# A change to a kernel

A Trainium2 kernel in raw Bass. Each change is traced through the code before it is run; then its result is given, and at the end why.

## The inputs

The reference program's inputs, by name, type and shape:

~~~text
x: float32 [8, 256, 256]
ctx_1024: float32 [8, 120, 256]
L0_ffn_w1_w: float32 [1024, 256]
L0_ffn_w1_s: float32 [1024]
L0_ffn_w2_w: float32 [1024, 256]
L0_ffn_w2_s: float32 [1024]
L0_ffn_h1_w: float32 [1024, 1024]
L0_ffn_h1_s: float32 [1024]
L0_ffn_h2_w: float32 [1024, 1024]
L0_ffn_h2_s: float32 [1024]
L0_ffn_w3_w: float32 [256, 1024]
L0_ffn_w3_s: float32 [256]
~~~

## The kernel

This version passes the check below. Lines that stand in the diff are not repeated here, as marked.

~~~python
import concourse.bass as bass
from concourse import mybir
from contextlib import ExitStack
NB = 8
TB = 256
D = 256
S = 120
F = 1024
# ... lines 9 to 14 stand in the diff
    ALU, ACT = mybir.AluOpType, mybir.ActivationFunctionType
    AX = mybir.AxisListType
    ctx = ExitStack()
    with ctx:
        def sb(name, shape, dt, where=ctx):
# ... lines 20 to 178 stand in the diff
                    if m < 8:
                        eng.wait_ge(s_mm[0], 2 * g + 1)
                        if g >= 2:
                            eng.wait_ge(s_hp, g - 1)
                        eng.activation(SL[:, g % 2, :], P[bank(t, 2 * m)][:, :], ACT.Silu,
                                       scale=sc[:, m:m + 1]).then_inc(s_sl, 1)
                    if m >= 1:
# ... lines 186 to 277 stand in the diff
                    if m < 8:
                        p = P[bank(t, 2 * m + 1)]
                        eng.wait_ge(s_mm[0], 2 * g + 2)
                        eng.wait_ge(s_sl, g + 1)
                        eng.scalar_tensor_tensor(out=p[:, :], in0=p[:, :], scalar=sc[:, 8 + m:9 + m], in1=SL[:, g % 2, :],
                                                 op0=ALU.mult, op1=ALU.mult).then_inc(s_hp, 1)
                    if m >= 1:
                        g -= 1
                        eng.wait_ge(s_hp, g + 1)
# ... lines 287 to 295 stand in the diff
                    eng.tensor_tensor(dst[1][:, m, :], p[:, :], dst[0][:, m, :].bitcast(f32),
                                      ALU.subtract).then_inc(s_a1[n], 1)
            def layer4(t):
                for half in range(2):
                    i = 2 * t + half
                    p = P[bank(t, 32 + half)]
                    if i == 0:
                        eng.wait_ge(s_s3, 16)
                    eng.wait_ge(s_mm[3], i + 1)
                    for j in range(2):
                        last = eng.tensor_tensor(SL[:, half, j * D:(j + 1) * D], p[:, j * D:(j + 1) * D], s3b[:, :], ALU.mult)
                    last.then_inc(s_y, 1)
# ... lines 308 to 389 stand in the diff
                if k < 16:
                    if k % 2 == 0:
                        eng.wait_ge(s_sl, 8 * tt + k // 2 + 1)
                    else:
                        eng.wait_ge(s_a1[0], 8 * tt + k // 2 + 1)
                elif k < 24:
                    eng.wait_ge(s_a1[1], 8 * tt + k - 16 + 1)
                elif k < 32:
# ... lines 398 to 426 stand in the diff
                        for k in range(8):
# ... lines 428 to 455 stand in the diff
    import numpy as np
    import concourse.bacc as bacc
    from concourse.bass_utils import run_bass_kernel_spmd
    def by_input(w):
        w = np.asarray(w)
        return w.T.reshape(-1, 128, w.shape[0]).transpose(1, 0, 2)
    c = np.asarray(ctx_1024)
    arrays = {
        "x": np.asarray(x).reshape(NB * TB, D),
        "ctx_tok": c.transpose(1, 0, 2),
        "ctx_feat": c.reshape(NB, S, 2, 128).transpose(3, 2, 0, 1),
        "w1": by_input(L0_ffn_w1_w), "w2": by_input(L0_ffn_w2_w),
        "h1": by_input(L0_ffn_h1_w), "h2": by_input(L0_ffn_h2_w),
        "w3": by_input(L0_ffn_w3_w),
        "cols": np.concatenate([np.asarray(s).reshape(8, 128).T for s in
                                (L0_ffn_w1_s, L0_ffn_w2_s, L0_ffn_h1_s, L0_ffn_h2_s)], axis=1),
        "s3": np.asarray(L0_ffn_w3_s).reshape(1, D),
    }
    nc = bacc.Bacc("TRN2", target_bir_lowering=False, num_devices=1)
    given, args = {}, []
    for name in _INS:
        a = np.ascontiguousarray(arrays[name])
        given[f"in_{name}"] = a
        args.append(nc.dram_tensor(f"in_{name}", a.shape, mybir.dt.from_np(a.dtype), kind="ExternalInput").ap())
    args.append(nc.dram_tensor("out", (NB * TB, D), mybir.dt.float32, kind="ExternalOutput").ap())
    xattn_ffn(nc, *args)
    r = run_bass_kernel_spmd(nc, [given], core_ids=[0])
    return r.results[0]["out"].reshape(NB, TB, D)
~~~

## The check

Each version is built for the chip and then run in the instruction-level simulator with its race detector on. The run must end, and the outputs must be finite and agree with the reference within bounds. A version can fail by a data race, a semaphore race, a deadlock, NaN or inf, wrong values, a read of memory that it has not written, or a refusal by the build. The simulator fills memory that was never written with NaN and refuses most reads of bytes that still belong to an earlier tile.

## Change 1, to the kernel above

~~~diff
--- before.py
+++ after.py
@@ -9,6 +9,11 @@
 NT = 4
 TT = 512
 EPS = 1e-5
+SETS = [(0, 3), (3, 6), (6, 8)]
+LOADS = [("w1", 0, 2), ("w2", 0, 2), ("h1", 0, 4), ("h1", 4, 4), ("h2", 0, 4), ("h2", 4, 4), ("w3", 0, 8)]
+CHECKS = [(n, k0, k, 1) for n, k0, nk in LOADS[:6] for k in range(k0, k0 + nk)] + [("w3", 0, 0, 4), ("w3", 0, 4, 4)]
+NC = len(CHECKS)
+FLAGS = [(0, 0, 4), (6, 4, 8), (7, 8, 12), (6, 0, NC)]
 def xattn_ffn(nc, x, ctx_tok, ctx_feat, w1, w2, h1, h2, w3, cols, s3, out):
     f32, f32r, u16, i32 = mybir.dt.float32, mybir.dt.float32r, mybir.dt.uint16, mybir.dt.int32
     bf16 = mybir.dt.bfloat16
@@ -20,159 +25,163 @@
             return where.enter_context(nc.sbuf_tensor(name, shape, dt))
         def sem(name):
             return ctx.enter_context(nc.semaphore(name))
-        raw = {n: nc.dram_tensor(f"raw_{n}", list(w.shape), f32, kind="Internal").ap()
-               for n, w in (("w1", w1), ("w2", w2), ("h1", h1), ("h2", h2), ("w3", w3))}
-        W1 = sb("W1", [128, 2, F], f32r)
-        W2 = sb("W2", [128, 2, F], f32r)
-        H1 = sb("H1", [128, 8, F], f32r)
-        H2 = sb("H2", [128, 8, F], f32r)
-        W3 = sb("W3", [128, 8, D], f32r)
+        shapes = {"w1": [128, 2, F], "w2": [128, 2, F], "h1": [128, 8, F], "h2": [128, 8, F], "w3": [128, 8, D]}
+        raw = {n: nc.dram_tensor(f"raw_{n}", sh, f32, kind="Internal").ap() for n, sh in shapes.items()}
+        short = {n: sb(f"{n}_r", sh, f32r) for n, sh in shapes.items()}
+        full = {n: w[:, :, :].bitcast(f32) for n, w in short.items()}
+        dram = {"w1": w1, "w2": w2, "h1": h1, "h2": h2, "w3": w3}
         xs = sb("xs", [128, 16, D], f32)
-        X = [sb(f"X{i}", [128, 2, 2048], f32r) for i in range(2)]
+        X = [sb(f"X{i}", [128, 2, TT], f32r) for i in range(2)]
         A = [sb(f"A{i}", [128, 8, TT], f32r) for i in range(2)]
+        B = [sb(f"B{i}", [128, 8, TT], f32r) for i in range(2)]
+        ct = sb("ct", [S, 2, D], f32)
+        cf = sb("cf", [128, 2, 2, S], f32)
+        xn = sb("xn", [128, 2, 2, D], f32)
+        xt = sb("xt", [128, 2, 2, TB], f32)
+        gl = sb("gl", [S, 2, TB], f32)
+        hh = sb("hh", [S, 2, TB], f32)
+        SL = sb("SL", [128, 2, TT], f32)
+        junk = sb("junk", [128, 1024], bf16)
         ident = sb("ident", [128, 128], f32)
         ones = sb("ones", [128, 1], f32)
         mhalf = sb("mhalf", [128, 2], f32)
         sc = sb("sc", [128, 32], f32)
         s3b = sb("s3b", [128, D], f32)
         st = sb("st", [128, 2, 2, 6], f32)
-        mv = sb("mv", [128, 32, 2], f32)
-        rs = sb("rs", [128, 32], f32)
-        fl = sb("fl", [128, 22], f32)
-        fs = sb("fs", [1, 22], f32)
-        ft = sb("ft", [1, 5], f32)
-        SL = sb("SL", [128, 2, TT], f32)
-        junk = SL[:, :, :].rearrange("p a t -> p (a t)").bitcast(bf16)[:, 0:1024]
-        early = ExitStack()
-        with early:
-            ct = sb("ct", [S, NB, D], f32, early)
-            cf = sb("cf", [128, 2, NB, S], f32, early)
-            xn = sb("xn", [128, 2, 2, D], f32, early)
-            xm = sb("xm", [128, 2, 2, D], f32, early)
-            xt = sb("xt", [128, 2, 2, TB], f32, early)
-            gl = sb("gl", [S, 2, TB], f32, early)
-            hh = sb("hh", [S, 2, TB], f32, early)
-        B = [sb(f"B{i}", [128, 8, TT], f32r) for i in range(2)]
+        mv = sb("mv", [128, 2, 2, 2], f32)
+        rs = sb("rs", [128, 2, 2], f32)
+        fl = sb("fl", [128, NC], f32)
+        ft = sb("ft", [1, 4], f32)
         P = [ctx.enter_context(nc.psum_tensor(f"P{i}", [128, 512], f32)) for i in range(8)]
         s_x = [sem(f"s_in{b}") for b in range(NB)]
-        s_ct, s_cf, s_sc, s_s3 = sem("s_ct"), sem("s_cf"), sem("s_sc"), sem("s_s3")
-        s_id, s_one, s_mh = sem("s_id"), sem("s_one"), sem("s_mh")
-        s_st, s_ag, s_rs, s_xn = sem("s_st"), sem("s_ag"), sem("s_rs"), sem("s_xn")
-        s_st2, s_ag2, s_rs2, s_xn2 = sem("s_st2"), sem("s_ag2"), sem("s_rs2"), sem("s_xn2")
-        s_ve = sem("s_ve")
-        s_t, s_xt, s_s, s_gl, s_h, s_o, s_x2 = (sem(n) for n in ("s_t", "s_xt", "s_s", "s_gl", "s_h", "s_o", "s_x2"))
-        s_t2, s_X0, s_X1 = sem("s_t2"), sem("s_X0"), sem("s_X1")
-        s_fl = sem("s_fl")
-        s_fp, s_fc, s_ft = sem("s_fp"), sem("s_fc"), sem("s_ft")
+        s_c = [sem(f"s_c{t}") for t in range(NT)]
+        s_sc, s_s3 = sem("s_sc"), sem("s_s3")
+        s_raw = {(n, k): sem(f"s_raw_{n}_{k}") for n, k, _ in LOADS}
+        s_w = {(n, k): sem(f"s_{n}_{k}") for n, k, _ in LOADS}
+        s_id, s_one, s_mh, s_ve = sem("s_id"), sem("s_one"), sem("s_mh"), sem("s_ve")
+        s_st = [sem("s_st1"), sem("s_st2")]
+        s_mv = [sem("s_mv1"), sem("s_mv2")]
+        s_rs = [sem("s_rs1"), sem("s_rs2")]
+        s_xn = [sem("s_xn1"), sem("s_xn2")]
+        s_tr = [sem("s_tr1"), sem("s_tr2")]
+        s_xt, s_gl, s_X0 = sem("s_xt"), sem("s_gl"), sem("s_X0")
+        s_s, s_o = sem("s_s"), sem("s_o")
+        s_h, s_x2, s_X1 = sem("s_h"), sem("s_x2"), sem("s_X1")
+        s_fl, s_fv, s_fp, s_ft = sem("s_fl"), sem("s_fv"), sem("s_fp"), sem("s_ft")
         s_mm = [sem(f"s_mm{n}") for n in (1, 2, 3, 4)]
         s_sl, s_hp = sem("s_sl"), sem("s_hp")
         s_a0 = [sem(f"s_a0{n}") for n in (1, 2, 3)]
         s_gp = [None, sem("s_gp2"), sem("s_gp3")]
         s_a1 = [sem(f"s_a1{n}") for n in (1, 2, 3)]
         s_y, s_y2, s_out = sem("s_y"), sem("s_y2"), sem("s_out")
-        loads = [("w1", 0, 2), ("w2", 0, 2), ("h1", 0, 4), ("h1", 4, 4), ("h2", 0, 4), ("h2", 4, 4), ("w3", 0, 8)]
-        dram = {"w1": w1, "w2": w2, "h1": h1, "h2": h2, "w3": w3}
-        tile = {"w1": W1, "w2": W2, "h1": H1, "h2": H2, "w3": W3}
-        s_raw = [sem(f"s_raw{i}") for i in range(len(loads))]
-        s_w = [sem(f"s_w{i}") for i in range(len(loads))]
-        checks = [(i, n, k) for i, (n, k0, nk) in enumerate(loads) if n != "w3" for k in range(k0, k0 + nk)]
-        checks += [(6, "w3", 0), (6, "w3", 4)]
-        NCK = {"w1": 4, "h1": 12, "h2": 20, "w3": 22}
-        def bank(t, i):
-            return (34 * t + i) % 8
-        block = ctx.enter_context(nc.Block())
         x_v = x.rearrange("(b j p) d -> b p j d", j=2, p=128)
         out_v = out.rearrange("(b j p) d -> b p j d", j=2, p=128)
+        def bank(t, i):
+            return (34 * t + i) % 6
+        def side(b):
+            if b == 1:
+                return P[4], P[5], P[4], P[5]
+            return (P[7], P[6], P[7], P[6]) if b % 2 else (P[6], P[7], P[6], P[7])
+        def arrived(eng, n, k):
+            eng.wait_ge(s_w[n, k], 16)
+        block = ctx.enter_context(nc.Block())
         @block.sync
         def _(eng):
-            def hop1(i):
-                n, k0, nk = loads[i]
-                eng.dma_start(raw[n][:, k0:k0 + nk, :], dram[n][:, k0:k0 + nk, :]).then_inc(s_raw[i], 16)
-            def hop2(i):
-                n, k0, nk = loads[i]
-                eng.wait_ge(s_raw[i], 16)
-                eng.dma_start(tile[n][:, k0:k0 + nk, :].bitcast(f32), raw[n][:, k0:k0 + nk, :]).then_inc(s_w[i], 16)
             def load_x(b):
                 eng.dma_start(xs[:, 2 * b:2 * b + 2, :], x_v[b]).then_inc(s_x[b], 16)
+            def load_c(t):
+                if t:
+                    eng.wait_ge(s_o, 2 * t)
+                eng.dma_start(cf[:, :, :, :], ctx_feat[:, :, 2 * t:2 * t + 2, :]).then_inc(s_c[t], 16)
+                eng.dma_start(ct[:, :, :], ctx_tok[:, 2 * t:2 * t + 2, :]).then_inc(s_c[t], 16)
+            def copy_w(i):
+                n, k, nk = LOADS[i]
+                eng.dma_start(raw[n][:, k:k + nk, :], dram[n][:, k:k + nk, :]).then_inc(s_raw[n, k], 16)
+            def load_w(i):
+                n, k, nk = LOADS[i]
+                eng.wait_ge(s_raw[n, k], 16)
+                eng.dma_start(full[n][:, k:k + nk, :], raw[n][:, k:k + nk, :]).then_inc(s_w[n, k], 16)
             load_x(0)
+            load_c(0)
             load_x(1)
-            eng.dma_start(cf[:, :, :, :], ctx_feat).then_inc(s_cf, 16)
-            eng.dma_start(ct[:, :, :], ctx_tok).then_inc(s_ct, 16)
+            copy_w(0)
+            copy_w(1)
+            load_w(0)
+            load_w(1)
+            eng.dma_start(sc[:, :], cols).then_inc(s_sc, 16)
+            copy_w(2)
+            copy_w(3)
+            load_w(2)
+            load_w(3)
             load_x(2)
             load_x(3)
-            eng.dma_start(sc[:, :], cols).then_inc(s_sc, 16)
+            load_c(1)
+            copy_w(4)
+            for i in range(4, len(LOADS)):
+                if i + 1 < len(LOADS):
+                    copy_w(i + 1)
+                load_w(i)
             eng.dma_start(s3b[:, :], s3.broadcast_to([128, D])).then_inc(s_s3, 16)
-            hop1(0)
-            hop1(1)
             for b in range(4, NB):
                 load_x(b)
-            hop2(0)
-            hop1(2)
-            hop2(1)
-            for i in range(2, len(loads)):
-                if i + 1 < len(loads):
-                    hop1(i + 1)
-                hop2(i)
             for t in range(NT):
+                if 2 <= t + 1 < NT:
+                    load_c(t + 1)
                 for half in range(2):
                     eng.wait_ge(s_y2, 2 * t + half + 1)
                     eng.dma_start(out_v[2 * t + half], xs[:, 4 * t + 2 * half:4 * t + 2 * half + 2, :]).then_inc(s_out, 16)
             eng.wait_ge(s_out, 16 * 2 * NT)
         @block.gpsimd
         def _(eng):
+            eng.memset(mhalf[:, :], -0.5).then_inc(s_mh, 1)
             eng.memset(ident[:, :], 0.0).then_inc(s_id, 1)
             eng.wait_ge(s_id, 1)
             eng.affine_select(out=ident[:, :], in_=ident[:, :], compare_op=ALU.not_equal, fill=1.0,
                               base=0, pattern=[[-1, 128]], channel_multiplier=1).then_inc(s_id, 1)
             eng.memset(ones[:, :], 1.0).then_inc(s_one, 1)
-            eng.memset(mhalf[:, :], -0.5).then_inc(s_mh, 1)
             eng.wait_ge(s_mh, 1)
+            def rstd(norm, b, n):
+                eng.wait_ge(s_mv[norm], b + 1)
+                eng.tensor_scalar(rs[:, norm, :], mv[:, norm, :, 1], EPS, None, ALU.add).then_inc(s_ve, 1)
+                eng.wait_ge(s_ve, n)
+                eng.tensor_tensor(rs[:, norm, :], rs[:, norm, :], mhalf[:, :], ALU.pow).then_inc(s_rs[norm], 1)
             n = 0
-            def rstd(at, s_in, v_in, s_done):
-                nonlocal n
-                eng.wait_ge(s_in, v_in)
-                eng.tensor_scalar(rs[:, at:at + 2], mv[:, at:at + 2, 1], EPS, None, ALU.add).then_inc(s_ve, 1)
-                n += 1
-                eng.wait_ge(s_ve, n)
-                eng.tensor_tensor(rs[:, at:at + 2], rs[:, at:at + 2], mhalf[:, :], ALU.pow).then_inc(s_done, 1)
-            rstd(0, s_ag, 1, s_rs)
-            for b in range(NB):
-                if b + 1 < NB:
-                    rstd(2 * b + 2, s_ag, b + 2, s_rs)
-                rstd(16 + 2 * b, s_ag2, b + 1, s_rs2)
+            for b in range(0, NB, 2):
+                for norm in range(2):
+                    for i in range(2):
+                        n += 1
+                        rstd(norm, b + i, n)
         @block.scalar
         def _(eng):
-            def check(c):
-                i, n, k = checks[c]
-                eng.wait_ge(s_w[i], 16)
-                low = tile[n][:, :, :].bitcast(u16)
-                src = low[:, k, 0::2] if n != "w3" else low[:, k:k + 4, 0::2]
-                dst = junk if n != "w3" else junk.rearrange("p (k o) -> p k o", k=4)
-                if c:
-                    eng.wait_ge(s_fl, c)
-                eng.activation(dst, src, ACT.Copy, accum_out=fl[:, c:c + 1]).then_inc(s_fl, 1)
-            def attend(b):
-                eng.wait_ge(s_t, b + 1)
+            checked = [0]
+            def check(many):
+                for _ in range(many):
+                    c = checked[0]
+                    n, k0, k, nk = CHECKS[c]
+                    arrived(eng, n, k0)
+                    if c:
+                        eng.wait_ge(s_fl, c if c < 12 else c - 2)
+                    eng.activation(junk[:, :].rearrange("p (k o) -> p k o", k=nk),
+                                   full[n].bitcast(u16)[:, k:k + nk, 0::2],
+                                   ACT.Copy, accum_out=fl[:, c:c + 1]).then_inc(s_fl, 1)
+                    checked[0] += 1
+            def copy_t(b):
+                eng.wait_ge(s_tr[0], b + 1)
                 if b >= 2:
                     eng.wait_ge(s_s, b - 1)
-                eng.activation(xt[:, b % 2, :, :], P[4 * (b % 2)][:, :].rearrange("p (c t) -> p c t", c=2),
+                eng.activation(xt[:, b % 2, :, :], side(b)[0][:, :].rearrange("p (c t) -> p c t", c=2),
                                ACT.Copy).then_inc(s_xt, 1)
+            def act_s(b):
                 eng.wait_ge(s_s, b + 1)
                 if b >= 2:
                     eng.wait_ge(s_h, b - 1)
-                eng.activation(gl[:, b % 2, :], P[4 * (b % 2) + 1][0:S, 0:TB], ACT.Gelu_apprx_tanh).then_inc(s_gl, 1)
+                eng.activation(gl[:, b % 2, :], side(b)[1][0:S, 0:TB], ACT.Gelu_apprx_tanh).then_inc(s_gl, 1)
             def first(b):
-                eng.wait_ge(s_t2, b + 1)
-                eng.activation(X[0][:, :, b * TB:(b + 1) * TB], P[4 * (b % 2) + 3][:, :].rearrange("p (c t) -> p c t", c=2),
+                eng.wait_ge(s_tr[1], b + 1)
+                if b >= 2 and b % 2 == 0:
+                    eng.wait_ge(s_mm[0], 16 * (b // 2))
+                eng.activation(X[0][:, :, (b % 2) * TB:(b % 2 + 1) * TB], side(b)[3][:, :].rearrange("p (c t) -> p c t", c=2),
                                ACT.Copy).then_inc(s_X0, 1)
-            for b in range(NB):
-                attend(b)
-                if b >= 1:
-                    first(b - 1)
-            first(NB - 1)
-            for c in range(22):
-                check(c)
-            eng.wait_ge(s_sc, 16)
             def layer1(t):
                 for m in range(9):
                     g = 8 * t + m
@@ -186,92 +195,101 @@
                         g -= 1
                         eng.wait_ge(s_hp, g + 1)
                         eng.activation(A[0][:, m - 1, :], P[bank(t, 2 * m - 1)][:, :], ACT.Copy).then_inc(s_a0[0], 1)
-            def layer(t, n):
+                    if t == 0 and m in (4, 5, 6, 7):
+                        check(1)
+            def layer(t, q):
+                n, (m0, m1) = 1 + q // 3, SETS[q % 3]
                 dst = (B, A)[n - 1]
-                for m in range(8):
+                for m in range(m0, m1):
                     p = P[bank(t, 8 + 8 * n + m)]
                     eng.wait_ge(s_mm[n], 8 * t + m + 1)
+                    if n == 2 and m == 0:
+                        eng.wait_ge(s_mm[1], 8 * t + 8)
                     eng.activation(dst[0][:, m, :], p[:, :], ACT.Gelu, scale=sc[:, 8 + 8 * n + m:9 + 8 * n + m]).then_inc(s_a0[n], 1)
                     eng.activation(p[:, :], p[:, :], ACT.Gelu, scale=sc[:, 8 + 8 * n + m:9 + 8 * n + m]).then_inc(s_gp[n], 1)
+            copy_t(0)
+            act_s(0)
+            copy_t(1)
+            act_s(1)
+            first(0)
+            check(4)
+            first(1)
+            eng.wait_ge(s_sc, 16)
             for t in range(NT):
                 if t:
                     eng.wait_ge(s_mm[3], 2 * t)
                     eng.wait_ge(s_y2, 2 * t)
                 layer1(t)
                 if t == 0:
-                    eng.wait_ge(s_X1, NB)
-                    eng.wait_ge(s_fl, 22)
-                layer(t, 1)
-                eng.wait_ge(s_mm[1], 8 * t + 8)
-                layer(t, 2)
+                    check(2)
+                for q in range(6):
+                    if q:
+                        layer(t, q - 1)
+                    if t + 1 < NT:
+                        b = 2 * t + 2
+                        if q == 0:
+                            copy_t(b)
+                            act_s(b)
+                        if q == 1:
+                            copy_t(b + 1)
+                            act_s(b + 1)
+                        if q == 2:
+                            first(b)
+                        if q == 3:
+                            first(b + 1)
+                    if t == 0 and q == 0:
+                        checked[0] = 12
+                    if t == 0 and q < 2:
+                        check(5)
+                layer(t, 5)
         @block.vector
         def _(eng):
-            def norm(src, at, b, dst, sems, first_norm):
-                s_1, s_2, s_r, s_n = sems
+            def stats(norm, b):
+                if norm == 0:
+                    eng.wait_ge(s_x[b], 16)
                 for j in range(2):
-                    eng.bn_stats(st[:, 0 if first_norm else 1, j, :], src[:, 2 * b + j, :]).then_inc(s_1, 1)
-                eng.wait_ge(s_1, 2 * b + 2)
+                    eng.bn_stats(st[:, norm, j, :], xs[:, 2 * b + j, :]).then_inc(s_st[norm], 1)
+                eng.wait_ge(s_st[norm], 2 * b + 2)
+                if b:
+                    eng.wait_ge(s_rs[norm], b)
                 for j in range(2):
-                    last = eng.bn_aggr(mv[:, at + j, :], st[:, 0 if first_norm else 1, j, :])
-                last.then_inc(s_2, 1)
-            def scale(src, at, b, dst, sems):
-                s_1, s_2, s_r, s_n = sems
-                eng.wait_ge(s_2, b + 1)
-                eng.wait_ge(s_r, b + 1)
+                    last = eng.bn_aggr(mv[:, norm, j, :], st[:, norm, j, :])
+                last.then_inc(s_mv[norm], 1)
+            def scale(norm, b):
+                if norm == 0 and b >= 2:
+                    eng.wait_ge(s_tr[1], b - 1)
+                eng.wait_ge(s_mv[norm], b + 1)
+                eng.wait_ge(s_rs[norm], b + 1)
+                if norm == 1:
+                    eng.wait_ge(s_tr[0], b + 1)
                 for j in range(2):
-                    last = eng.tensor_scalar(dst[:, b % 2, j, :], src[:, 2 * b + j, :], mv[:, at + j, 0:1],
-                                             rs[:, at + j:at + j + 1], ALU.subtract, ALU.mult)
-                last.then_inc(s_n, 1)
-            one = (s_st, s_ag, s_rs, s_xn)
-            two = (s_st2, s_ag2, s_rs2, s_xn2)
-            def norm1(b):
-                eng.wait_ge(s_x[b], 16)
-                norm(xs, 2 * b, b, xn, one, True)
-            def scale1(b):
-                if b >= 2:
-                    eng.wait_ge(s_t, b - 1)
-                scale(xs, 2 * b, b, xn, one)
+                    last = eng.tensor_scalar(xn[:, b % 2, j, :], xs[:, 2 * b + j, :], mv[:, norm, j, 0:1],
+                                             rs[:, norm, j:j + 1], ALU.subtract, ALU.mult)
+                last.then_inc(s_xn[norm], 1)
             def gate(b):
                 eng.wait_ge(s_gl, b + 1)
                 if b >= 2:
                     eng.wait_ge(s_o, b - 1)
-                eng.tensor_tensor(hh[:, b % 2, :], P[4 * (b % 2) + 1][0:S, 0:TB], gl[:, b % 2, :], ALU.mult).then_inc(s_h, 1)
+                eng.tensor_tensor(hh[:, b % 2, :], side(b)[1][0:S, 0:TB], gl[:, b % 2, :], ALU.mult).then_inc(s_h, 1)
             def resid(b):
                 eng.wait_ge(s_o, b + 1)
-                eng.tensor_tensor(xs[:, 2 * b:2 * b + 2, :], P[4 * (b % 2) + 2][:, :].rearrange("p (j d) -> p j d", j=2),
-                                  xs[:, 2 * b:2 * b + 2, :], ALU.add).then_inc(s_x2, 1)
+                r = xs[:, 2 * b:2 * b + 2, :]
+                eng.tensor_tensor(r, side(b)[2][:, :].rearrange("p (j d) -> p j d", j=2), r, ALU.add).then_inc(s_x2, 1)
                 eng.wait_ge(s_x2, b + 1)
-                norm(xs, 16 + 2 * b, b, xm, two, False)
-            def scale2(b):
-                if b >= 2:
-                    eng.wait_ge(s_t2, b - 1)
-                scale(xs, 16 + 2 * b, b, xm, two)
+                stats(1, b)
             def second(b):
                 eng.wait_ge(s_X0, b + 1)
-                eng.tensor_tensor(X[1][:, :, b * TB:(b + 1) * TB], P[4 * (b % 2) + 3][:, :].rearrange("p (c t) -> p c t", c=2),
-                                  X[0][:, :, b * TB:(b + 1) * TB].bitcast(f32), ALU.subtract).then_inc(s_X1, 1)
-            norm1(0)
-            scale1(0)
-            for b in range(NB):
-                if b + 1 < NB:
-                    norm1(b + 1)
-                gate(b)
-                if b + 1 < NB:
-                    scale1(b + 1)
-                if b >= 1:
-                    second(b - 1)
-                resid(b)
-                scale2(b)
-            second(NB - 1)
-            for i, c in enumerate((4, 12, 20, 22)):
+                at = slice((b % 2) * TB, (b % 2 + 1) * TB)
+                eng.tensor_tensor(X[1][:, :, at], side(b)[3][:, :].rearrange("p (c t) -> p c t", c=2),
+                                  X[0][:, :, at].bitcast(f32), ALU.subtract).then_inc(s_X1, 1)
+            def check(c):
+                n, k0, k, _ = CHECKS[c]
+                arrived(eng, n, k0)
+                eng.tensor_reduce(fl[:, c:c + 1], full[n].bitcast(u16)[:, k, 0::2], AX.X, ALU.max).then_inc(s_fv, 1)
+            def flag(i):
                 eng.wait_ge(s_fp, i + 1)
-                lo = (0, 4, 12, 20)[i]
-                if i:
-                    eng.wait_ge(s_ft, i)
-                eng.tensor_reduce(ft[0:1, i:i + 1], P[7][0:1, lo:c], AX.X, ALU.max).then_inc(s_ft, 1)
-            eng.wait_ge(s_ft, 4)
-            eng.tensor_reduce(ft[0:1, 4:5], ft[0:1, 0:4], AX.X, ALU.max).then_inc(s_ft, 1)
-            eng.wait_ge(s_sc, 16)
+                p, lo, hi = FLAGS[i]
+                eng.tensor_reduce(ft[0:1, i:i + 1], P[p][0:1, lo:hi], AX.X, ALU.max).then_inc(s_ft, 1)
             def layer1(t):
                 for m in range(9):
                     g = 8 * t + m
@@ -287,9 +305,12 @@
                         eng.wait_ge(s_a0[0], g + 1)
                         eng.tensor_tensor(A[1][:, m - 1, :], P[bank(t, 2 * m - 1)][:, :], A[0][:, m - 1, :].bitcast(f32),
                                           ALU.subtract).then_inc(s_a1[0], 1)
-            def layer(t, n):
+                    if t == 0 and m == 7:
+                        flag(1)
+            def layer(t, q):
+                n, (m0, m1) = 1 + q // 3, SETS[q % 3]
                 dst = (B, A)[n - 1]
-                for m in range(8):
+                for m in range(m0, m1):
                     p = P[bank(t, 8 + 8 * n + m)]
                     eng.wait_ge(s_gp[n], 8 * t + m + 1)
                     eng.wait_ge(s_a0[n], 8 * t + m + 1)
@@ -308,82 +329,113 @@
                     eng.wait_ge(s_y, i + 1)
                     r = xs[:, 2 * i:2 * i + 2, :]
                     eng.tensor_tensor(r, SL[:, half, :].rearrange("p (j d) -> p j d", j=2), r, ALU.add).then_inc(s_y2, 1)
+            stats(0, 0)
+            scale(0, 0)
+            stats(0, 1)
+            scale(0, 1)
+            gate(0)
+            resid(0)
+            gate(1)
+            scale(1, 0)
+            resid(1)
+            second(0)
+            scale(1, 1)
+            flag(0)
+            second(1)
+            eng.wait_ge(s_sc, 16)
             for t in range(NT):
                 layer1(t)
-                layer(t, 1)
-                layer(t, 2)
+                for q in range(6):
+                    if q:
+                        layer(t, q - 1)
+                    if t == 0 and q == 0:
+                        check(10)
+                        check(11)
+                        flag(2)
+                    if t + 1 < NT:
+                        b = 2 * t + 2
+                        if q == 0:
+                            stats(0, b)
+                            scale(0, b)
+                            stats(0, b + 1)
+                            scale(0, b + 1)
+                            gate(b)
+                        if q == 1:
+                            resid(b)
+                            scale(1, b)
+                            gate(b + 1)
+                        if q == 2:
+                            second(b)
+                            resid(b + 1)
+                            if t == 0:
+                                flag(3)
+                            scale(1, b + 1)
+                        if q == 3:
+                            second(b + 1)
+                layer(t, 5)
                 layer4(t)
         @block.tensor
         def _(eng):
-            def turn(b, src, dst, done):
+            def turn(norm, b):
+                if b == 0 and norm == 0:
+                    eng.wait_ge(s_id, 2)
+                eng.wait_ge(s_xn[norm], b + 1)
+                dst = side(b)[3 if norm else 0]
                 for c in range(2):
                     for j in range(2):
                         last = eng.transpose(dst[:, c * TB + j * 128:c * TB + (j + 1) * 128],
-                                             src[:, b % 2, j, c * 128:(c + 1) * 128], ident[:, :])
-                last.then_inc(done, 1)
-            def turn1(b):
-                if b == 0:
-                    eng.wait_ge(s_id, 2)
-                eng.wait_ge(s_xn, b + 1)
-                if b >= 2:
-                    eng.wait_ge(s_xt, b - 1)
-                turn(b, xn, P[4 * (b % 2)], s_t)
+                                             xn[:, b % 2, j, c * 128:(c + 1) * 128], ident[:, :])
+                last.then_inc(s_tr[norm], 1)
             def score(b):
-                if b == 0:
-                    eng.wait_ge(s_cf, 16)
+                eng.wait_ge(s_c[b // 2], 32)
                 eng.wait_ge(s_xt, b + 1)
-                if b >= 2:
-                    eng.wait_ge(s_h, b - 1)
                 for c in range(2):
-                    last = eng.matmul(P[4 * (b % 2) + 1][0:S, 0:TB], cf[:, c, b, :], xt[:, b % 2, c, :],
+                    last = eng.matmul(side(b)[1][0:S, 0:TB], cf[:, c, b % 2, :], xt[:, b % 2, c, :],
                                       start=(c == 0), stop=(c == 1))
                 last.then_inc(s_s, 1)
             def weigh(b):
-                if b == 0:
-                    eng.wait_ge(s_ct, 16)
                 eng.wait_ge(s_h, b + 1)
-                if b >= 2:
-                    eng.wait_ge(s_x2, b - 1)
                 for j in range(2):
-                    last = eng.matmul(P[4 * (b % 2) + 2][:, j * D:(j + 1) * D], hh[:, b % 2, j * 128:(j + 1) * 128],
-                                      ct[:, b, :], start=True, stop=True)
+                    last = eng.matmul(side(b)[2][:, j * D:(j + 1) * D], hh[:, b % 2, j * 128:(j + 1) * 128],
+                                      ct[:, b % 2, :], start=True, stop=True)
                 last.then_inc(s_o, 1)
-            def turn2(b):
-                eng.wait_ge(s_xn2, b + 1)
-                if b >= 2:
-                    eng.wait_ge(s_X1, b - 1)
-                turn(b, xm, P[4 * (b % 2) + 3], s_t2)
-            turn1(0)
-            for b in range(NB):
-                score(b)
-                if b + 1 < NB:
-                    turn1(b + 1)
-                if b >= 1:
-                    turn2(b - 1)
-                weigh(b)
-            turn2(NB - 1)
-            eng.wait_ge(s_X1, NB)
-            for i, c in enumerate((4, 12, 20, 22)):
-                eng.wait_ge(s_fl, c)
-                if i == 0:
-                    eng.wait_ge(s_one, 1)
-                else:
-                    eng.wait_ge(s_ft, i)
-                lo = (0, 4, 12, 20)[i]
-                eng.matmul(P[7][0:1, lo:c], ones[:, :], fl[:, lo:c], start=True, stop=True).then_inc(s_fp, 1)
-            eng.wait_ge(s_ft, 5)
-            def product(out_, lhs, lk, rhs, rk, start, stop, general):
-                last = None
+            def flag(i):
+                p, lo, hi = FLAGS[i]
+                eng.wait_ge(s_fl, hi if hi <= 8 else hi - 2)
+                if hi > 8:
+                    eng.wait_ge(s_fv, 2)
+                eng.matmul(P[p][0:1, lo:hi], ones[:, :], fl[:, lo:hi], start=True, stop=True).then_inc(s_fp, 1)
+            def attend(t, q, k):
+                b = 2 * t + 2
+                if (q, k) == (0, 4):
+                    eng.wait_ge(s_X1, b)
+                    turn(0, b)
+                if (q, k) == (0, 6):
+                    score(b)
+                if (q, k) == (1, 3):
+                    weigh(b)
+                if (q, k) == (1, 5):
+                    turn(0, b + 1)
+                if (q, k) == (1, 7):
+                    eng.wait_ge(s_x2, b + 1)
+                    score(b + 1)
+                if (q, k) == (2, 2):
+                    eng.wait_ge(s_h, b + 2)
+                    turn(1, b)
+                if (q, k) == (2, 4):
+                    weigh(b + 1)
+                if (q, k) == (2, 6) and t == 0:
+                    eng.wait_ge(s_X1, b + 1)
+                    flag(3)
+                if (q, k) == (3, 3):
+                    eng.wait_ge(s_X1, b + 1)
+                    turn(1, b + 1)
+            def product(out_, a, r, start, stop):
                 for h in range(2):
-                    a = lhs[h] if isinstance(lhs, list) else lhs
-                    r = rhs[h] if isinstance(rhs, list) else rhs
-                    a, r = lk(a), rk(r)
-                    if general:
-                        a, r = a.bitcast(f32), r.bitcast(f32)
-                    last = eng.matmul(out_, a, r, start=start and h == 0, stop=stop and h == 1)
+                    last = eng.matmul(out_, a[h], r[h], start=start and h == 0, stop=stop and h == 1)
                 return last
             def free(t, i):
-                n = 34 * t + i - 8
+                n = 34 * t + i - 6
                 if n < 0:
                     return
                 tt, k = divmod(n, 34)
@@ -398,29 +450,45 @@
                     eng.wait_ge(s_a1[2], 8 * tt + k - 24 + 1)
                 else:
                     eng.wait_ge(s_y, 2 * tt + k - 32 + 1)
+            def weight(n, general):
+                w = (full if general else short)[n]
+                return lambda k, at: [w[:, k, at]] * 2
+            def parts(act, general):
+                def of(k, at):
+                    both = [a[:, k, at] for a in act]
+                    return [a.bitcast(f32) for a in both] if general else both
+                return of
             def layer1(t, general):
+                xp = parts(X, general)
                 for m in range(8):
-                    for v, w in enumerate((W1, W2)):
+                    if t == 0 and m == 7:
+                        flag(1)
+                    for v, n in enumerate(("w1", "w2")):
                         free(t, 2 * m + v)
                         for k in range(2):
-                            last = product(P[bank(t, 2 * m + v)][:, :], w, lambda a: a[:, k, m * 128:(m + 1) * 128],
-                                           X, lambda r: r[:, k, t * TT:(t + 1) * TT], k == 0, k == 1, general)
+                            last = product(P[bank(t, 2 * m + v)][:, :], weight(n, general)(k, slice(m * 128, (m + 1) * 128)),
+                                           xp(k, slice(0, TT)), k == 0, k == 1)
                         last.then_inc(s_mm[0], 1)
-            def layer(t, n, general):
-                w, src = (H1, H2)[n - 1], (A, B)[n - 1]
-                for half in range(2):
+            def layer(t, n, general, steps=range(24)):
+                w, src = weight(("h1", "h2")[n - 1], general), parts((A, B)[n - 1], general)
+                for s, (m0, m1) in enumerate(SETS):
                     for k in range(8):
-                        if half == 0:
+                        if 8 * s + k not in steps:
+                            continue
+                        if s == 0:
                             eng.wait_ge(s_a1[n - 1], 8 * t + k + 1)
-                        for m in range(4 * half, 4 * half + 4):
+                        for m in range(m0, m1):
                             i = 8 + 8 * n + m
                             if k == 0:
                                 free(t, i)
-                            last = product(P[bank(t, i)][:, :], w, lambda a: a[:, k, m * 128:(m + 1) * 128],
-                                           src, lambda r: r[:, k, :], k == 0, k == 7, general)
+                            last = product(P[bank(t, i)][:, :], w(k, slice(m * 128, (m + 1) * 128)),
+                                           src(k, slice(0, TT)), k == 0, k == 7)
                             if k == 7:
                                 last.then_inc(s_mm[n], 1)
+                        if t + 1 < NT:
+                            attend(t, 3 * (n - 1) + s, k)
             def layer4(t, general):
+                w, src = weight("w3", general), parts(A, general)
                 for half in range(2):
                     free(t, 32 + half)
                     for j in range(2):
@@ -428,28 +496,47 @@
                             if half == 0 and j == 0:
                                 eng.wait_ge(s_a1[2], 8 * t + k + 1)
                             o = (2 * half + j) * 128
-                            last = product(P[bank(t, 32 + half)][:, j * D:(j + 1) * D], A, lambda a: a[:, k, o:o + 128],
-                                           W3, lambda r: r[:, k, :], k == 0, k == 7, general)
+                            last = product(P[bank(t, 32 + half)][:, j * D:(j + 1) * D], src(k, slice(o, o + 128)),
+                                           w(k, slice(0, D)), k == 0, k == 7)
                     last.then_inc(s_mm[3], 1)
-            stages = [(("w1",), (0, 1), lambda t, g: layer1(t, g)),
-                      (("h1",), (2, 3), lambda t, g: layer(t, 1, g)),
-                      (("h2",), (4, 5), lambda t, g: layer(t, 2, g)),
-                      (("w3",), (6,), lambda t, g: layer4(t, g))]
-            def either(flag, work):
-                v = eng.value_load(ft[0:1, flag:flag + 1].bitcast(i32))
+            def either(i, work):
+                eng.wait_ge(s_ft, i + 1)
+                v = eng.value_load(ft[0:1, i:i + 1].bitcast(i32))
                 with eng.If(v != 0):
                     work(True)
                 with eng.Else():
                     work(False)
-            for n, (_, ld, work) in enumerate(stages):
-                for i in ld:
-                    eng.wait_ge(s_w[i], 16)
-                either(n, lambda g: work(0, g))
+            turn(0, 0)
+            score(0)
+            turn(0, 1)
+            weigh(0)
+            score(1)
+            turn(1, 0)
+            weigh(1)
+            eng.wait_ge(s_one, 1)
+            flag(0)
+            turn(1, 1)
+            for n, k, _ in LOADS[:2]:
+                arrived(eng, n, k)
+            eng.wait_ge(s_X1, 2)
+            either(0, lambda g: layer1(0, g))
+            arrived(eng, "h1", 0)
+            either(1, lambda g: layer(0, 1, g, range(4)))
+            flag(2)
+            arrived(eng, "h1", 4)
+            either(2, lambda g: layer(0, 1, g, range(4, 24)))
+            for n, k, _ in LOADS[4:]:
+                arrived(eng, n, k)
             def rest(g):
+                layer(0, 2, g)
+                layer4(0, g)
                 for t in range(1, NT):
-                    for _, _, work in stages:
-                        work(t, g)
-            either(4, rest)
+                    eng.wait_ge(s_X1, 2 * t + 2)
+                    layer1(t, g)
+                    layer(t, 1, g)
+                    layer(t, 2, g)
+                    layer4(t, g)
+            either(3, rest)
 _INS = ["x", "ctx_tok", "ctx_feat", "w1", "w2", "h1", "h2", "w3", "cols", "s3"]
 def kernel(x, ctx_1024, L0_ffn_w1_w, L0_ffn_w1_s, L0_ffn_w2_w, L0_ffn_w2_s, L0_ffn_h1_w, L0_ffn_h1_s,
            L0_ffn_h2_w, L0_ffn_h2_s, L0_ffn_w3_w, L0_ffn_w3_s):
~~~

### Trace

1. The diff, in order.
 - Module constants: SETS, LOADS, CHECKS, NC, FLAGS.
 - Allocation: weights become `short`/`full` views. X shrinks to [128,2,512], the early pool goes, junk gets its own tile, and ct/cf hold two batches.
 - Semaphores: per-norm lists, s_c per tile, s_w keyed by load, s_fv new.
 - `bank` is now modulo 6; `side` places attention in P4 to P7.
 - sync: new load order, and load_c waits on s_o.
 - gpsimd: rstd by pairs, rs two columns per norm.
 - scalar: check counter, attention pieces inside tile 0 to 2 layers, check(1) inside layer1.
 - vector: stats/scale share xn; check(10), check(11) and flag readers are spread out.
 - tensor: turn/score/weigh inlined, flag(i) matmuls into P6/P7, layer steps by SETS, `free` distance 6, `either` waits on s_ft.

2. Constants. LOADS[:6] gives w1 k 0-1 (c=0,1), w2 (2,3), h1 k 0-7 (4 to 11), h2 (12 to 19); w3 adds 20 and 21. NC is 22. FLAGS covers columns 0:4, 4:8, 8:12 and 0:22. fl[128,22] and ft[1,4] match.

3. Does SBUF still fit? Weights 8+8+32+32+8 KiB, xs 16, X 8, A 32, B 32 make 180224 bytes. The small tiles add about 24324: ct 2048, cf 1920, xn 4096, xt 4096, gl and hh 4096, SL 4096, junk 2048, ident 512, s3b 1024, and 388 for the rest. The sum 204548 lies under the roughly 208 KiB (212992) that the Trainium skill (SBUF) calls usable. PSUM keeps eight tensors of one bank. This closes.

4. Opening attention, b=0 and b=1. side(0) is P6,P7,P6,P7; side(1) is P4,P5,P4,P5. Could weigh(0) overwrite P6 while copy_t(0) reads it? weigh(0) waits `s_h` 1, which follows gate, gl, s_s 1 and s_xt 1, the increment of that copy. turn(1,0) into P7 waits `s_xn[1]` 1, and scale(1,0) is after gate(0), whose s_h increment weigh(0) already awaited. weigh(1) into P4 waits s_h 2, past copy_t(1). turn(1,1) into P5 follows that same wait. flag(0) writes P6 columns 0:4 after turn(1,0), whose wait implies s_x2 1, so resid(0) has finished reading P6. Ordered.

5. xn, shared by both norms. scale(1,0) rewrites xn slot 0 and waits `s_tr[0]` 1, the last first-norm transpose of slot 0; scale(1,1) waits 2. mv: stats(0,1) waits `s_rs[0]` 1 before its bn_aggr, so gpsimd has read mv. rs: the second rstd of norm 0 waits s_mv[0] 2, whose bn_aggr stands behind scale(0,0) on VectorE, a strict FIFO by the Trainium skill. gpsimd order (norm 0: b 0,1; norm 1: b 0,1) meets vector order stats(0,0), stats(0,1), resid(0), resid(1). No cycle there.

6. Loads on sync. load_c(1) waits s_o 2 behind load_w(3); s_o 2 comes from weigh(1), which needs x(0), x(1) and c(0), all issued earlier. The h1 halves are also issued before that wait. Closed. `s_c` takes 32 from two DMAs and waiters ask for 32, the full total.

7. Start of the product on tensor. PE passes flag(0) with s_fl 4: scalar runs `check(4)` after first(0), on c=0..3, so s_fl reaches 4 without any product. Vector's flag(0) then raises s_ft to 1, second(1) raises s_X1 to 2, and either(0) enters layer1(0, g). Bank 4 is used for i=4, after s_X1 2, so resid(1) has finished with it.

8. Who brings s_fl to 8, and before what? On PE, layer1 has at the head of each trip
 `if t == 0 and m == 7:` / `flag(1)`, and then the two products of that m. flag(1) has hi=8, so it runs `eng.wait_ge(s_fl, 8)`.
 The only increments of s_fl are in scalar's check. check(4) leaves 4. Scalar's layer1 has, at the end of each trip, `if t == 0 and m in (4, 5, 6, 7):` / `check(1)`.
 Trip m=4: waits s_mm[0] 9, SL, the A[0] copy, then check c=4, s_fl 5.
 Trip m=5: waits 11, s_fl 6. Trip m=6: waits `2 * g + 1` = 13, s_fl 7.
 Trip m=7: first `eng.wait_ge(s_mm[0], 2 * g + 1)` with g=7, that is 15; check c=7 comes only after it.
 PE by then has run m=0..6, two increments each: s_mm[0] is 14. The 15th belongs to the first product of m=7, which stands behind flag(1) in the same stream.

9. Can anything break the ring? Vector's check increments s_fv, not s_fl. The loop over checks 12 to 21 runs after layer1 on scalar. Both arms of `either(0, ...)` call the same layer1 with the same flag(1), so the weight contents do not matter. A completed product of m=6 gives 14 and no more; a matmul issued later in program order cannot increment earlier. So PE waits for s_fl 8 with s_fl at 7, scalar waits for s_mm[0] 15 with it at 14. Vector stops too: its m=7 trip needs s_mm[0] 16. The ring is closed on every schedule.

10. Do the m=0..6 products reach that point? free at distance 6: i=6 reuses bank 0 and waits k=0, s_sl 1; i=13 needs k=7, odd, s_a1[0] 4. Vector and scalar deliver the latter one trip late: s_a1[0] 4 comes in trip m=4, which needs products 0 to 9. PE gets to m=7 unobstructed, and stands at flag(1).

11. The remaining places, briefly. flag(2) waits s_fl 10 and s_fv 2; check(2) follows layer1 on scalar, and check(10), check(11) follow it on vector, so both depend on the stuck trip. The later attention slots (q, k) are never reached. Before the stop, every operand looks legal: VectorE reads one PSUM input per instruction, gpsimd touches SBUF only, and junk's [128,1,1024] view matches the u16 stride-2 source.

12. Weighing: space, PSUM sharing and the shared xn close with printed waits. The one fault found is certain and sits in tile 0 of layer1: PE at flag(1) against scalar's check of c=7. No access before it was found unordered. The forecast is that the run stops there, with PE, scalar and vector waiting on each other.

Verdict before the run: it deadlocks (chance of passing: 3 in 100).

### Result

The version deadlocked.

~~~text
DeadlockException: Deadlock detected!
simulate(): machine quiescent with 37 timeline(s) still parked — deadlock:
  core 0 I-138: parked on SemWait { wait: SyncWait { sync_type: semaphore, id: 134, ant_name: Some("s_mv1"), wait_mode: sem_ge_imm, wait_value: Some(3), wait_reg: None }, receive_overhead_ns: 35 }
  core 0 I-1542: parked on SemWait { wait: SyncWait { sync_type: semaphore, id: 150, ant_name: Some("s_fl"), wait_mode: sem_ge_imm, wait_value: Some(8), wait_reg: None }, receive_overhead_ns: 29 }
[cut]
~~~

## Trying a fix

Step 8 found it: the parked wait on `s_fl` 8 is flag(1)'s. Scalar's four checks must finish by trip 6, so they move to trips 3 to 6. Also mended: weigh(3) overwrites turn(1,2)'s P7 without waiting for second(2), hence `s_X1` at (2, 4).

~~~diff
--- before.py
+++ after.py
@@ -196,5 +196,5 @@
                         eng.wait_ge(s_hp, g + 1)
                         eng.activation(A[0][:, m - 1, :], P[bank(t, 2 * m - 1)][:, :], ACT.Copy).then_inc(s_a0[0], 1)
-                    if t == 0 and m in (4, 5, 6, 7):
+                    if t == 0 and m in (3, 4, 5, 6):
                         check(1)
             def layer(t, q):
@@ -424,4 +424,5 @@
                     turn(1, b)
                 if (q, k) == (2, 4):
+                    eng.wait_ge(s_X1, b + 1)
                     weigh(b + 1)
                 if (q, k) == (2, 6) and t == 0:
~~~

Scalar trip 6 needs only `s_mm[0]` 13 while the tensor queue has given 14, so `s_fl` reaches 8 before product 15. The new wait for `s_X1` 3 needs turn(1,2), first(2) and second(2), all reachable without weigh(3); resid(3) follows second(2). No space changes. Later flags need 10 and 20 increments, which the checks supply. The remaining risk is another hidden ordering fault in the attention slots, judged small. Chance of passing: 86 in 100.

The patched version passed the check.

The run confirms that the version with both hunks passes; it was not run on a chip. The patch cures the ring. It tested neither hunk alone, so the P7 race is argued from code, not shown. "Scalar trip 6 needs only `s_mm[0]` 13" is false: it also waits for `s_hp` 6, which vector gives once `s_mm[0]` is 12, so the wait closes no ring. Moving `flag(1)` behind the m=7 products would also break the ring.

## Why change 1 failed

The rule is from the code: in-order streams must not wait in a circle, so a count awaited before a product may not rest on work that needs that product. Before the change scalar made all 22 checks ahead of `layer1`, and PE made its flag products before any weight product. A chip would hang too, whatever the weights, since both arms of `either(0, ...)` run this code (not run).

The trace in hindsight. The forecast was right, by the real cause; steps 8 and 9 decided it, and their counts hold.

Step 4 is false: "flag(0) writes P6 columns 0:4". `FLAGS[0]` is `(0, 0, 4)`, so it writes P0. Step 1 has the same slip: "flag(i) matmuls into P6/P7" does not hold for flag(0).

Step 12 is false: "PSUM sharing" does not close with printed waits. In the failing version `turn(1, b)` at (2, 2) and `weigh(b + 1)` at (2, 4) both write P7. The latter waits only for `s_h` b+2, from `gate(b + 1)`, which vector runs before `second(b)` reads P7. Before the change those results had separate banks, `P[4 * (b % 2) + 2]` and `P[4 * (b % 2) + 3]`. Step 11 passed over the slots as never reached.

The deadlock came first, so no run showed this race. The patched version puts `weigh(b + 1)` behind `second(b)` with `s_X1` b+1.

To carry over. When a wait is inserted into an engine's loop, count what its producer can deliver from the trips already issued before it: here one trip of offset between the check and the flag closed a ring. When banks are shared anew, check each later write against every read of what the bank held before, even past the first fault found.
